# A change to a kernel

A Trainium2 kernel in raw Bass. Each change is traced through the code before it is run; then its result is given, and at the end why.

## The inputs

From the reference program:

~~~python
kernel_name = 'mk_dlrm_tower_d1_rec_r8_9b7a50'
~~~

The reference program's inputs, by name, type and shape:

~~~text
r_bottom_mlp_out: float32 [2048, 128]
ids: int32 [2048, 27]
tbl_0: float32 [1250, 128]
tbl_1: float32 [1250, 128]
tbl_2: float32 [125000, 128]
tbl_3: float32 [1250, 128]
tbl_4: float32 [1000, 128]
tbl_5: float32 [1250, 128]
tbl_6: float32 [12500, 128]
tbl_7: float32 [1000, 128]
tbl_8: float32 [1250, 128]
tbl_9: float32 [1000, 128]
tbl_10: float32 [1250, 128]
tbl_11: float32 [1000, 128]
tbl_12: float32 [1000, 128]
tbl_13: float32 [1250, 128]
tbl_14: float32 [1250, 128]
tbl_15: float32 [1000, 128]
tbl_16: float32 [1250, 128]
tbl_17: float32 [12500, 128]
tbl_18: float32 [12500, 128]
tbl_19: float32 [12500, 128]
tbl_20: float32 [1000, 128]
tbl_21: float32 [1250, 128]
tbl_22: float32 [12500, 128]
tbl_23: float32 [1250, 128]
tbl_24: float32 [1000, 128]
tbl_25: float32 [12500, 128]
tbl_26: float32 [12500, 128]
W_top1: float32 [607, 512]
b_top1: float32 [512]
W_top2: float32 [512, 256]
b_top2: float32 [256]
W_top3: float32 [256, 1]
~~~

## The kernel

This version passes the check below.

~~~python
from contextlib import ExitStack
import concourse.bass as bass
from concourse import mybir
F32 = mybir.dt.float32
F32R = mybir.dt.float32r
I32 = mybir.dt.int32
U32 = mybir.dt.uint32
ALU = mybir.AluOpType
ACT = mybir.ActivationFunctionType
P = 128
QUADS = 4
QS = P // QUADS
HALF = 2 * P
BANK = 512
BANKS = 5
SELECTED = 10
SPAN = 8
RING = 5
TILE_SLOTS = 2
STAGE = 3
def table_chunks(rows):
    chunks = -(-rows // P)
    while rows % chunks:
        chunks += 1
    return rows // chunks, chunks
def dlrm_tower(nc, bottom, ids, sel_ids, gather_tables, select_tables, w_top1, b_top1, w_top2, b_top2, w_top3, out):
    B, D = bottom.shape
    NGA, NSEL = len(gather_tables), len(select_tables)
    NF = NGA + NSEL
    HALVES = B // HALF
    TILES = 2 * HALVES
    PAIRS = NF * (NF - 1) // 2
    H1, H2 = w_top1.shape[1], w_top2.shape[1]
    M1, M2 = H1 // P, H2 // P
    QN = HALF // QUADS
    assert D == P and w_top1.shape[0] == D + PAIRS + D and NF < QS and M1 == 4 and M2 == 2
    NG = NF - 1
    PAIR_ROWS = [min(P, PAIRS - a) for a in range(0, PAIRS, P)]
    CH = len(PAIR_ROWS)
    X_ORDER = [CH] + list(reversed(range(CH)))
    X_ROWS = PAIR_ROWS + [D]
    PACKS = []
    for f in range(1, NF):
        k, g = f * (f - 1) // 2, 0
        while g < f:
            n = min(f - g, P - k % P)
            PACKS.append((f, g, n, k // P, k % P))
            k, g = k + n, g + n
    PACKS.sort(key=lambda pack: -pack[3])
    PACKS_OF = [len([pack for pack in PACKS if pack[3] == c]) for c in range(CH)]
    POOL_PACKS = PACKS[5::6]
    SP_PACKS, ACT_PACKS = [[pack for pack in PACKS if pack not in POOL_PACKS][n::2] for n in range(2)]
    POOL_PACKS_OF = [len([pack for pack in POOL_PACKS if pack[3] == c]) for c in range(CH)]
    assert CH == 3
    NGR = -(-NGA // 4)
    GROUPS = [list(range(g * NGA // NGR, (g + 1) * NGA // NGR)) for g in range(NGR)]
    shapes = sorted({t.shape[0] for t in select_tables})
    FOURS = []
    for rows in shapes:
        of_shape = [i for i in range(NSEL) if select_tables[i].shape[0] == rows]
        FOURS += [(of_shape[a:a + 4],) + table_chunks(rows) for a in range(0, len(of_shape), 4)]
    K = FOURS[0][1]
    assert all(k == K for _, k, _ in FOURS) and all(four[-1] - four[0] == len(four) - 1 for four, _, _ in FOURS)
    CHUNKS = [table_chunks(t.shape[0])[1] for t in select_tables]
    CHUNK_AT = [sum(CHUNKS[:i]) for i in range(NSEL)]
    TWOS = [(four[a:a + 2], k, chunks) for four, k, chunks in FOURS for a in range(0, len(four), 2)]
    TWOS = TWOS[:1] + TWOS[-1:] + TWOS[1:-2] + [([i], k, chunks) for four, k, chunks in TWOS[-2:-1] for i in four]
    TABLE_ORDER = [i for two, _, _ in TWOS for i in two]
    SETS = [TWOS] + [FOURS] * (HALVES - 1)
    ONEHOTS = [[(j, c) for j, (_, _, chunks) in enumerate(sets) for c in range(chunks)] for sets in SETS]
    OH_AT = [sum(len(one) for one in ONEHOTS[:h]) for h in range(HALVES + 1)]
    ROW_IDS = sorted({c for _, _, c in FOURS})
    ROW_AT = {c: sum(x for x in ROW_IDS if x < c) for c in ROW_IDS}
    GRAMS = P // QUADS // SPAN
    TWO = QUADS // 2
    SIDE = P // 2
    ROWS = SIDE + TWO * NF
    COLS = TWO * NG
    def rows_behind(h, j):
        if h:
            return range(NGR) if j == max(0, len(FOURS) - 2) else range(0)
        return range(j - 1, NGR if j == len(TWOS) - 1 else j) if 0 < j <= NGR else range(0)
    def bottom_behind(h):
        return max(0, len(FOURS) - 2) if h else len(TWOS) - 1
    assert len(TWOS) - 1 <= NGR
    SET_START = [four[0] for four, _, _ in TWOS]
    use, fill, used, upto = {}, {}, [0] * BANKS, {}
    def take(*key):
        n = use["next"] = use.get("next", -1) + 1
        use[key] = (n % BANKS, used[n % BANKS])
        used[n % BANKS] += 1
        if key[0] != "select" and key[:2] != ("mlp1", HALVES - 1):
            fill[key] = len(fill) + 1
    def take_mlp(h, *layers):
        for layer in layers:
            for m in range({"mlp1": 2, "mlp2": M2, "mlp3": 1}[layer]):
                take(layer, h, m)
    for h in range(HALVES):
        for j, (four, _, _) in enumerate(SETS[h]):
            for b in range(-(-len(four) // 2)):
                take("select", h, j, b)
            for g in rows_behind(h, j):
                take("rows", 2 * h, g)
            if j == bottom_behind(h):
                take("bottom", h)
        upto["gram", 2 * h] = list(used)
        if h > 1:
            take_mlp(h - 2, "mlp2", "mlp3")
        for g in range(NGR):
            take("rows", 2 * h + 1, g)
        upto["gram", 2 * h + 1] = list(used)
        if 0 < h < HALVES - 1:
            take_mlp(h - 1, "mlp1")
    take_mlp(HALVES - 2, "mlp1")
    take_mlp(HALVES - 1, "mlp1")
    take_mlp(HALVES - 2, "mlp2")
    for m in range(2):
        fill["mlp1", HALVES - 1, m] = len(fill) + 1
    take_mlp(HALVES - 2, "mlp3")
    take_mlp(HALVES - 1, "mlp2", "mlp3")
    ids_v = ids.rearrange("(n p) f -> p n f", p=P)
    bottom_v = bottom.rearrange("(m b p) d -> m p b d", b=HALF // P, p=P)
    out_v = out.rearrange("(m s t b) one -> m t s (b one)", s=QUADS, t=2, b=QS)
    grams = nc.dram_tensor("grams", [TILES, QUADS, NF, NG, QS], F32, kind="Internal").ap()
    with ExitStack() as ctx:
        def sb(name, shape, dt=F32):
            return ctx.enter_context(nc.sbuf_tensor(name, shape, dt))
        def sem(name):
            return ctx.enter_context(nc.semaphore(name))
        ident = sb("ident", [P, P])
        row_id = sb("row_id", [P, sum(ROW_IDS)], I32)
        ids_all = sb("ids_all", [P, TILES, NGA], I32)
        ids_bc = sb("ids_bc", [P, NSEL, HALF], I32)
        onehot = sb("onehot", [P, RING, 4 * HALF], F32R)
        tab_hi = sb("tab_hi", [P, sum(CHUNKS), D], F32R)
        tab_lo = sb("tab_lo", [P, sum(CHUNKS), D], F32R)
        emb = sb("emb", [P, TILE_SLOTS, NGA, D])
        embT = sb("embT", [P, 2, P, NF])
        inter = sb("inter", [P, COLS, QS])
        misc = sb("misc", [P, (CH + 2) * HALF])
        x_hi = sb("x_hi", [P, CH + 2, HALF], F32R)
        x_lo = sb("x_lo", [P, CH + 2, HALF], F32R)
        w1_hi = sb("w1_hi", [P, CH + 1, H1], F32R)
        w1_lo = sb("w1_lo", [P, CH + 1, H1], F32R)
        w2 = sb("w2", [P, M1, H2])
        w3 = sb("w3", [P, M2])
        b1 = sb("b1", [P, M1])
        b2 = sb("b2", [P, M2])
        h1 = sb("h1", [P, M1, HALF])
        h2 = sb("h2", [P, M2, HALF])
        packed = misc[:, 0:CH * HALF].rearrange("p (c n) -> p c n", c=CH)
        bot = misc[:, CH * HALF:(CH + 1) * HALF].rearrange("p (b d) -> p b d", d=D)
        y = misc[0:1, (CH + 1) * HALF:]
        longest, short = max(CHUNKS) * D, min(CHUNKS) * D
        stage = [inter[:, :, :].rearrange("p c n -> p (c n)"), h1[:, :, :].rearrange("p m n -> p (m n)"), misc]
        assert longest <= COLS * QS and longest <= (CH + 2) * HALF and D * (HALF // P) == HALF
        assert short <= M1 * HALF and all(CHUNKS[i] * D <= short for n, i in enumerate(TABLE_ORDER) if n % STAGE == 1)
        w1_raw = [h1[:, :, :].rearrange("p m n -> p (m n)").rearrange("p (c n) -> p c n", n=H1),
                  h2[:, :, :].rearrange("p (o m) n -> p o (m n)", o=1)]
        w1_bot = [packed[:, 0:2, :].rearrange("p c n -> p (c n)"), h2[:, :, :].rearrange("p m n -> p (m n)")]
        work = ctx.enter_context(nc.psum_tensor("work", [P, BANKS, BANK], F32))
        row_idf = ctx.enter_context(nc.psum_tensor("row_idf", [P, sum(ROW_IDS)], F32))
        gram = ctx.enter_context(nc.psum_tensor("gram", [P, 2, SPAN, SIDE], F32))
        ids_loaded = [sem("ids_loaded_first"), sem("ids_loaded_rest")]
        ids_bc_first = [sem(f"ids_bc_first_{j}") for j in range(len(TWOS))]
        ids_bc_loaded = sem("ids_bc_loaded")
        row_id_ready = sem("row_id_ready")
        row_idf_ready = sem("row_idf_ready")
        ident_zeroed = sem("ident_zeroed")
        ident_ready = sem("ident_ready")
        gram_zeroed = sem("gram_zeroed")
        table_staged = [sem(f"table_staged_{i}") for i in range(STAGE)]
        table_hi = sem("table_hi")
        table_lo = sem("table_lo")
        w1_bot_loaded = sem("w1_bot_loaded")
        w1_loaded = sem("w1_loaded")
        w1_bot_summed = sem("w1_bot_summed")
        w1_hi_ready = sem("w1_hi_ready")
        w1_split = sem("w1_split")
        weights_loaded = sem("weights_loaded")
        gathered = [[sem(f"gathered_{t}_{g}") for g in range(NGR)] for t in range(TILE_SLOTS)]
        onehot_ready = sem("onehot_ready")
        onehot_used = sem("onehot_used")
        filled = sem("filled")
        freed = [sem(f"freed_{b}") for b in range(BANKS)]
        grammed = sem("grammed")
        extracted = sem("extracted")
        stored = sem("stored")
        packs_loaded = [sem(f"packs_loaded_{c}") for c in range(CH)]
        packs_pool = [sem(f"packs_pool_{c}") for c in range(CH)]
        packed_hi_ready = sem("packed_hi_ready")
        packed_split = sem("packed_split")
        bot_loaded = sem("bot_loaded")
        bottom_hi_ready = sem("bottom_hi_ready")
        y_stored = sem("y_stored")
        block = ctx.enter_context(nc.Block())
        def bank(*key):
            return work[:, use[key][0], :]
        def is_filled(eng, *key):
            eng.wait_ge(filled, fill[key])
        def is_freed(eng, *key):
            eng.wait_ge(freed[use[key][0]], use[key][1] + 1)
        def freeing(*key):
            return freed[use[key][0]]
        def by_tile(*key):
            return bank(*key)[:, 0:HALF].rearrange("d (s t b) -> d t s b", s=QUADS, t=2)
        def load_packs(eng, h, packs, loaded):
            both = grams[2 * h:2 * h + 2].rearrange("t s f g n -> (t s) f g n")
            for f, g, n, c, k in packs:
                eng.dma_start(packed[k:k + n, c, :].rearrange("k (s n) -> k s n", s=2 * QUADS),
                              both[:, f, g:g + n, :].rearrange("s k n -> k s n")).then_inc(loaded[c], 16)
        @block.sync
        def _(sp):
            sp.dma_start(ids_all[:, 0:2, :], ids_v[:, 0:2, :]).then_inc(ids_loaded[0], 16)
            for n, i in enumerate(TABLE_ORDER):
                if n >= STAGE:
                    sp.wait_ge(table_lo, n - STAGE + 1)
                k, chunks = table_chunks(select_tables[i].shape[0])
                for part in (slice(0, k // 16 * 16), slice(k // 16 * 16, k)):
                    sp.dma_start(stage[n % STAGE][part, 0:chunks * D],
                                 select_tables[i].rearrange("(p c) d -> p (c d)", c=chunks)[part, :]).then_inc(table_staged[n % STAGE], 16)
                if i in SET_START:
                    j = SET_START.index(i)
                    two = slice(i, i + len(TWOS[j][0]))
                    sp.dma_start(ids_bc[:, two, :], sel_ids[0][:, two, :].to_broadcast([P, len(TWOS[j][0]), HALF])).then_inc(ids_bc_first[j], 16)
                if n == 3:
                    sp.dma_start(ids_all[:, 2:, :], ids_v[:, 2:, :]).then_inc(ids_loaded[1], 16)
            sp.wait_ge(table_lo, NSEL)
            sp.dma_start(bot[:, :, :], bottom_v[0]).then_inc(bot_loaded, 16)
            sp.wait_ge(w1_split, 1)
            for c, k in enumerate(PAIR_ROWS):
                sp.dma_start(w1_raw[c // 2][0:k, c % 2, :], w_top1[D + c * P:D + c * P + k, :]).then_inc(w1_loaded, 16)
            def store(t):
                sp.wait_ge(extracted, (t + 1) * GRAMS)
                for q in range(QUADS):
                    row, col = q // TWO * SIDE + q % TWO * NF, q % TWO * NG
                    sp.dma_start(grams[t, q, 1:NF, :, :], inter[row + 1:row + NF, col:col + NG, :]).then_inc(stored, 16)
                sp.wait_ge(stored, 16 * QUADS * (t + 1))
            for h in range(HALVES):
                if h + 1 < HALVES:
                    sp.wait_ge(onehot_ready, OH_AT[h + 1])
                    sp.dma_start(ids_bc[:, :, :], sel_ids[h + 1].to_broadcast([P, NSEL, HALF])).then_inc(ids_bc_loaded, 16)
                store(2 * h)
                if h + 1 < HALVES:
                    is_filled(sp, "bottom", h)
                    sp.dma_start(bot[:, :, :], bottom_v[h + 1]).then_inc(bot_loaded, 16)
                store(2 * h + 1)
                if h:
                    sp.wait_ge(packed_split, CH * h)
                load_packs(sp, h, PACKS if h + 1 < HALVES else SP_PACKS, packs_loaded)
            sp.wait_ge(y_stored, 16 * HALVES)
        @block.gpsimd
        def _(pool):
            for c in ROW_IDS:
                pool.iota(row_id[:, ROW_AT[c]:ROW_AT[c] + c], pattern=[[1, c]], base=0, channel_multiplier=c).then_inc(row_id_ready, 1)
            pool.wait_ge(ident_zeroed, 1)
            pool.affine_select(out=ident[:, :], in_=ident[:, :], compare_op=ALU.not_equal, fill=1.0,
                               base=0, pattern=[[-1, P]], channel_multiplier=1).then_inc(ident_ready, 1)
            pool.wait_ge(ids_loaded[0], 16)
            for t in range(TILES):
                if t == 2:
                    pool.wait_ge(ids_loaded[1], 16)
                for g, features in enumerate(GROUPS):
                    if t >= TILE_SLOTS:
                        is_filled(pool, "rows", t - TILE_SLOTS, g)
                    for f in features:
                        pool.indirect_dma_start(
                            out=emb[:, t % TILE_SLOTS, f, :], out_offset=None, in_=gather_tables[f],
                            in_offset=bass.IndirectOffsetOnAxis(ap=ids_all[:, t, f:f + 1].bitcast(U32), axis=0),
                        ).then_inc(gathered[t % TILE_SLOTS][g], 16)
            pool.wait_ge(packed_split, CH * (HALVES - 1))
            pool.wait_ge(stored, 16 * QUADS * TILES)
            load_packs(pool, HALVES - 1, POOL_PACKS, packs_pool)
        @block.tensor
        def _(pe):
            def take_bank(*key):
                b, n = use[key]
                if n:
                    pe.wait_ge(freed[b], n)
                return work[:, b, :]
            def select(h, j):
                four, k, chunks = SETS[h][j]
                banks = [take_bank("select", h, j, b) for b in range(-(-len(four) // 2))]
                for c in range(chunks):
                    at = OH_AT[h] + ONEHOTS[h].index((j, c))
                    pe.wait_ge(onehot_ready, at + 1)
                    for i, f in enumerate(four):
                        if h == 0 and c == 0:
                            pe.wait_ge(table_lo, TABLE_ORDER.index(f) + 1)
                        out = banks[i // 2][:, i % 2 * HALF:(i % 2 + 1) * HALF]
                        for part in (tab_hi, tab_lo):
                            mm = nc.tensor.matmul(out, part[0:k, CHUNK_AT[f] + c, :], onehot[0:k, at % RING, i * HALF:(i + 1) * HALF],
                                                  start=(c == 0 and i % 2 == 0 and part is tab_hi),
                                                  stop=(c == chunks - 1 and part is tab_lo), skip_group_check=True)
                    mm.then_inc(onehot_used, 1)
            def rows(t, groups):
                for g in groups:
                    features = GROUPS[g]
                    pe.wait_ge(gathered[t % TILE_SLOTS][g], (t // TILE_SLOTS + 1) * 16 * len(features))
                    out = take_bank("rows", t, g)
                    for j, f in enumerate(features):
                        last = nc.tensor.transpose(out[:, j * P:(j + 1) * P], emb[:, t % TILE_SLOTS, f, :], ident[:, :])
                    last.then_inc(filled, 1)
            def products(t, us):
                for b, n in enumerate(upto["gram", t]):
                    pe.wait_ge(freed[b], n)
                for u in us:
                    n = t * GRAMS + u
                    if n == 0:
                        pe.wait_ge(gram_zeroed, 1)
                    if n >= 2:
                        pe.wait_ge(extracted, n - 1)
                    for q in range(SPAN):
                        a = (u * SPAN + q) * QUADS
                        for side in range(2):
                            two = embT[:, t % 2, a + side * TWO:a + (side + 1) * TWO, :]
                            last = nc.tensor.matmul(gram[side * SIDE:side * SIDE + TWO * NF, n % 2, q, 0:COLS], two.rearrange("d s f -> d (s f)"),
                                                    two[:, :, 0:NG], start=True, stop=True)
                    last.then_inc(grammed, 1)
            def bottom_rows(h):
                pe.wait_ge(bot_loaded, (h + 1) * 16)
                out = take_bank("bottom", h)
                for b in range(HALF // P):
                    last = nc.tensor.transpose(out[:, b * P:(b + 1) * P], bot[:, b, :], ident[:, :])
                last.then_inc(filled, 1)
            def mlp1(h, chunks=X_ORDER):
                if h == 0:
                    pe.wait_ge(w1_split, 3)
                blocks = [(take_bank if X_ORDER[0] in chunks else bank)("mlp1", h, m // 2)[:, m % 2 * HALF:(m % 2 + 1) * HALF] for m in range(M1)]
                for c in chunks:
                    n = X_ORDER.index(c)
                    k, at = X_ROWS[c], c + h % 2 if c == CH else c
                    if c == CH:
                        is_freed(pe, "bottom", h)
                    else:
                        pe.wait_ge(packed_split, h * CH + n)
                    for m, out in enumerate(blocks):
                        cols = slice(m * P, (m + 1) * P)
                        nc.tensor.matmul(out, w1_hi[0:k, c, cols], x_hi[0:k, at, :], start=(n == 0 and m % 2 == 0), stop=False, skip_group_check=True)
                        nc.tensor.matmul(out, w1_hi[0:k, c, cols], x_lo[0:k, at, :], start=False, stop=False, skip_group_check=True)
                        last = nc.tensor.matmul(out, w1_lo[0:k, c, cols], x_hi[0:k, at, :], start=False, stop=(n == CH), skip_group_check=True)
                        if n == CH and m % 2:
                            last.then_inc(filled, 1)
            def mlp2(h):
                if h == 0:
                    pe.wait_ge(weights_loaded, 16 * 4)
                for m in range(M2):
                    out = take_bank("mlp2", h, m)[:, 0:HALF]
                    for c in range(M1):
                        if m == 0:
                            is_freed(pe, "mlp1", h, c // 2)
                        last = nc.tensor.matmul(out, w2[:, c, m * P:(m + 1) * P], h1[:, c, :], start=(c == 0), stop=(c == M1 - 1))
                    last.then_inc(filled, 1)
            def mlp3(h):
                out = take_bank("mlp3", h, 0)[0:1, 0:HALF]
                for c in range(M2):
                    is_freed(pe, "mlp2", h, c)
                    last = nc.tensor.matmul(out, w3[:, c:c + 1], h2[:, c, :], start=(c == 0), stop=(c == M2 - 1))
                last.then_inc(filled, 1)
            pe.wait_ge(ident_ready, 1)
            for h in range(HALVES):
                for j in range(len(SETS[h])):
                    select(h, j)
                    rows(2 * h, rows_behind(h, j))
                    if j == bottom_behind(h):
                        bottom_rows(h)
                if h > 1:
                    mlp2(h - 2)
                products(2 * h, range(GRAMS))
                if h > 1:
                    mlp3(h - 2)
                rows(2 * h + 1, range(NGR))
                if 0 < h < HALVES - 1:
                    mlp1(h - 1)
                products(2 * h + 1, range(GRAMS))
            mlp1(HALVES - 2)
            mlp1(HALVES - 1, X_ORDER[:1])
            mlp2(HALVES - 2)
            mlp1(HALVES - 1, X_ORDER[1:])
            mlp3(HALVES - 2)
            mlp2(HALVES - 1)
            mlp3(HALVES - 1)
        def rows_out(eng, copy, t, g):
            f, k = GROUPS[g][0], len(GROUPS[g])
            is_filled(eng, "rows", t, g)
            copy(embT[:, t % 2, :, f:f + k],
                 bank("rows", t, g)[:, 0:k * P].rearrange("d (f n) -> d n f", n=P)).then_inc(freeing("rows", t, g), 1)
        @block.vector
        def _(dve):
            dve.memset(ident[:, :], 0.0).then_inc(ident_zeroed, 1)
            dve.memset(gram[P // QUADS:SIDE, :, :, :], 0.0).then_inc(gram_zeroed, 1)
            dve.wait_ge(row_id_ready, len(ROW_IDS))
            nc.vector.tensor_copy(row_idf[:, :], row_id[:, :]).then_inc(row_idf_ready, 1)
            dve.wait_ge(row_idf_ready, 1)
            def split_table(n):
                i = TABLE_ORDER[n]
                rows = slice(CHUNK_AT[i], CHUNK_AT[i] + CHUNKS[i])
                dve.wait_ge(table_hi, n + 1)
                nc.vector.tensor_tensor(tab_lo[0:K, rows, :].rearrange("p c d -> p (c d)"), stage[n % STAGE][0:K, 0:CHUNKS[i] * D],
                                        tab_hi[0:K, rows, :].rearrange("p c d -> p (c d)").bitcast(F32), ALU.subtract).then_inc(table_lo, 1)
            def one_hot(h, n):
                j, c = ONEHOTS[h][n]
                four, k, chunks = SETS[h][j]
                at = OH_AT[h] + n
                if h == 0 and c == 0:
                    dve.wait_ge(ids_bc_first[j], 16)
                elif n == 0:
                    dve.wait_ge(ids_bc_loaded, 16 * h)
                if at >= RING:
                    dve.wait_ge(onehot_used, at - RING + 1)
                width = len(four) * HALF
                nc.vector.tensor_tensor(onehot[0:k, at % RING, 0:width],
                                        ids_bc[0:k, four[0]:four[-1] + 1, :].rearrange("p i n -> p (i n)"),
                                        row_idf[0:k, ROW_AT[chunks] + c:ROW_AT[chunks] + c + 1].to_broadcast([k, width]), ALU.is_equal).then_inc(onehot_ready, 1)
            def split_w1_bottom():
                dve.wait_ge(w1_bot_loaded, 32)
                nc.vector.tensor_tensor(w1_bot[0], w1_bot[0], w1_bot[1], ALU.add).then_inc(w1_bot_summed, 1)
                dve.wait_ge(w1_bot_summed, 1)
                nc.vector.tensor_copy(w1_hi[:, CH, :], w1_bot[0]).then_inc(w1_hi_ready, 1)
                dve.wait_ge(w1_hi_ready, 1)
                nc.vector.tensor_tensor(w1_lo[:, CH, :], w1_bot[0], w1_hi[:, CH, :].bitcast(F32), ALU.subtract).then_inc(w1_split, 1)
            def split_w1():
                dve.wait_ge(w1_loaded, 16 * CH)
                parts = [(PAIR_ROWS[1], slice(0, 2), w1_raw[0]), (PAIR_ROWS[2], slice(2, 3), w1_raw[1])]
                for k, cs, raw in parts:
                    nc.vector.tensor_copy(w1_hi[0:k, cs, :], raw[0:k, :, :]).then_inc(w1_hi_ready, 1)
                for n, (k, cs, raw) in enumerate(parts):
                    dve.wait_ge(w1_hi_ready, n + 2)
                    nc.vector.tensor_tensor(w1_lo[0:k, cs, :], raw[0:k, :, :], w1_hi[0:k, cs, :].bitcast(F32), ALU.subtract).then_inc(w1_split, 1)
            def relu_last(h, ms):
                for m in ms:
                    if m % 2 == 0:
                        is_filled(dve, "mlp1", h, m // 2)
                    last = nc.vector.tensor_scalar(h1[:, m, :], bank("mlp1", h, m // 2)[:, m % 2 * HALF:(m % 2 + 1) * HALF], b1[:, m:m + 1], 0.0, ALU.add, ALU.max)
                    if m % 2:
                        last.then_inc(freeing("mlp1", h, m // 2), 1)
            def relu2_last():
                h = HALVES - 2
                for m in range(M2):
                    is_filled(dve, "mlp2", h, m)
                    nc.vector.tensor_scalar(h2[:, m, :], bank("mlp2", h, m)[:, 0:HALF], b2[:, m:m + 1], 0.0, ALU.add, ALU.max).then_inc(freeing("mlp2", h, m), 1)
            def round_last(c):
                h, k = HALVES - 1, X_ROWS[c]
                is_filled(dve, "mlp1", h - 1, 1)
                dve.wait_ge(packs_loaded[c], 16 * (PACKS_OF[c] * (h + 1) - POOL_PACKS_OF[c]))
                dve.wait_ge(packs_pool[c], 16 * POOL_PACKS_OF[c])
                nc.vector.tensor_copy(x_hi[0:k, c, :], packed[0:k, c, :]).then_inc(packed_hi_ready, 1)
            def split_packed(h):
                for n, c in enumerate(X_ORDER[1:]):
                    if h + 1 == HALVES:
                        round_last(c)
                    k = X_ROWS[c]
                    dve.wait_ge(packed_hi_ready, h * CH + n + 1)
                    nc.vector.tensor_tensor(x_lo[0:k, c, :], packed[0:k, c, :], x_hi[0:k, c, :].bitcast(F32), ALU.subtract).then_inc(packed_split, 1)
            def split_bottom(h):
                at = CH + h % 2
                dve.wait_ge(bottom_hi_ready, h + 1)
                nc.vector.tensor_tensor(x_lo[:, at, :].rearrange("d (t s b) -> d t s b", t=2, s=QUADS), by_tile("bottom", h),
                                        x_hi[:, at, :].bitcast(F32).rearrange("d (t s b) -> d t s b", t=2, s=QUADS), ALU.subtract).then_inc(freeing("bottom", h), 1)
            tables = 0
            for h in range(HALVES):
                for n, (j, c) in enumerate(ONEHOTS[h]):
                    if h == 0 and c == 0:
                        for _ in TWOS[j][0]:
                            split_table(tables)
                            tables += 1
                    one_hot(h, n)
                if h == 0:
                    split_w1_bottom()
                split_bottom(h)
                if h:
                    split_packed(h - 1)
                for g in range(1, NGR, 2):
                    rows_out(dve, nc.vector.tensor_copy, 2 * h + 1, g)
                if h == 0:
                    split_w1()
            relu_last(HALVES - 2, range(M1))
            split_packed(HALVES - 1)
            relu2_last()
            relu_last(HALVES - 1, range(2, M1))
        @block.scalar
        def _(act):
            def round_tables(j):
                for i in TWOS[j][0]:
                    n, rows = TABLE_ORDER.index(i), slice(CHUNK_AT[i], CHUNK_AT[i] + CHUNKS[i])
                    act.wait_ge(table_staged[n % STAGE], 32 * (n // STAGE + 1))
                    nc.scalar.copy(tab_hi[0:K, rows, :].rearrange("p c d -> p (c d)"), stage[n % STAGE][0:K, 0:CHUNKS[i] * D]).then_inc(table_hi, 1)
            def load_weights():
                act.wait_ge(table_lo, NSEL)
                act.dma_start(w1_bot[0], w_top1[0:D, :]).then_inc(w1_bot_loaded, 16)
                act.dma_start(w1_bot[1], w_top1[D + PAIRS:, :]).then_inc(w1_bot_loaded, 16)
                act.dma_start(w2[:, :, :], w_top2.rearrange("(c p) n -> p c n", p=P)).then_inc(weights_loaded, 16)
                with nc.allow_non_contiguous_dma(reason="a few hundred elements"):
                    act.dma_start(w3[:, :], w_top3.rearrange("(c p) one -> p (c one)", p=P)).then_inc(weights_loaded, 16)
                    act.dma_start(b1[:, :], b_top1.rearrange("(c p) -> p c", p=P)).then_inc(weights_loaded, 16)
                    act.dma_start(b2[:, :], b_top2.rearrange("(c p) -> p c", p=P)).then_inc(weights_loaded, 16)
            def select_out(h, j):
                four, k, chunks = SETS[h][j]
                act.wait_ge(onehot_used, OH_AT[h] + max(x for x, one in enumerate(ONEHOTS[h]) if one[0] == j) + 1)
                for b in range(-(-len(four) // 2)):
                    two = four[2 * b:2 * b + 2]
                    f, n = NGA + two[0], len(two)
                    nc.scalar.copy(embT[:, :, :, f:f + n], bank("select", h, j, b)[:, 0:n * HALF].rearrange("d (f i p) -> d i p f", f=n, p=P)
                                   ).then_inc(freeing("select", h, j, b), 1)
            def extract(t, u):
                n = t * GRAMS + u
                act.wait_ge(grammed, n + 1)
                if t:
                    act.wait_ge(stored, 16 * QUADS * t)
                nc.scalar.copy(inter[0:ROWS, :, u * SPAN:(u + 1) * SPAN],
                               gram[0:ROWS, n % 2, :, 0:COLS].rearrange("f q g -> f g q")).then_inc(extracted, 1)
            def round_packed(h):
                if h:
                    is_filled(act, "mlp1", h - 1, 1)
                for c in X_ORDER[1:]:
                    k = X_ROWS[c]
                    act.wait_ge(packs_loaded[c], 16 * PACKS_OF[c] * (h + 1))
                    nc.scalar.copy(x_hi[0:k, c, :], packed[0:k, c, :]).then_inc(packed_hi_ready, 1)
            def round_bottom(h):
                is_filled(act, "bottom", h)
                if h > 1:
                    is_filled(act, "mlp1", h - 2, 1)
                nc.scalar.copy(x_hi[:, CH + h % 2, :].rearrange("d (t s b) -> d t s b", t=2, s=QUADS), by_tile("bottom", h)).then_inc(bottom_hi_ready, 1)
            def relu1(h):
                if h == 0:
                    act.wait_ge(weights_loaded, 16 * 4)
                for m in range(M1 if h + 1 < HALVES else 2):
                    if m % 2 == 0:
                        is_filled(act, "mlp1", h, m // 2)
                    last = nc.scalar.activation(h1[:, m, :], bank("mlp1", h, m // 2)[:, m % 2 * HALF:(m % 2 + 1) * HALF], ACT.Relu, bias=b1[:, m:m + 1])
                    if m % 2:
                        last.then_inc(freeing("mlp1", h, m // 2), 1)
            def relu2(h):
                for m in range(M2):
                    is_filled(act, "mlp2", h, m)
                    nc.scalar.activation(h2[:, m, :], bank("mlp2", h, m)[:, 0:HALF], ACT.Relu, bias=b2[:, m:m + 1]).then_inc(freeing("mlp2", h, m), 1)
            def result(h):
                is_filled(act, "mlp3", h, 0)
                if h:
                    act.wait_ge(y_stored, 16 * h)
                nc.scalar.copy(y[:, :], bank("mlp3", h, 0)[0:1, 0:HALF]).then_inc(freeing("mlp3", h, 0), 1)
                is_freed(act, "mlp3", h, 0)
                act.dma_start(out_v[h], y[:, :].rearrange("o (t s b) -> o t s b", t=2, s=QUADS)).then_inc(y_stored, 16)
            for h in range(HALVES):
                if h:
                    act.wait_ge(grammed, 2 * h * GRAMS)
                if h == 0:
                    round_tables(0)
                    round_tables(1)
                for j in range(len(SETS[h])):
                    select_out(h, j)
                    if h == 0:
                        if j + 2 < len(TWOS):
                            round_tables(j + 2)
                        elif j + 2 == len(TWOS):
                            load_weights()
                    for g in rows_behind(h, j):
                        rows_out(act, nc.scalar.copy, 2 * h, g)
                    if j == bottom_behind(h):
                        round_bottom(h)
                if h > 1:
                    relu2(h - 2)
                if h:
                    round_packed(h - 1)
                for u in range(GRAMS):
                    extract(2 * h, u)
                if h > 1:
                    result(h - 2)
                for g in range(0, NGR, 2):
                    rows_out(act, nc.scalar.copy, 2 * h + 1, g)
                if 0 < h < HALVES - 1:
                    relu1(h - 1)
                for u in range(GRAMS):
                    extract(2 * h + 1, u)
            last = HALVES - 1
            act.wait_ge(packed_split, CH * last)
            act.wait_ge(stored, 16 * QUADS * TILES)
            load_packs(act, HALVES - 1, ACT_PACKS, packs_loaded)
            relu1(last)
            result(last - 1)
            relu2(last)
            result(last)
NF = 27
D = 128
def kernel(**inputs):
    import numpy as _np
    import concourse.bacc as _bacc
    from concourse import mybir as _mybir
    from concourse.bass_utils import run_bass_kernel_spmd as _run
    nc = _bacc.Bacc("TRN2", target_bir_lowering=False, num_devices=1)
    arrays = {}
    def take(name, a):
        a = _np.ascontiguousarray(a)
        arrays[f"in_{name}"] = a
        return nc.dram_tensor(f"in_{name}", a.shape, _mybir.dt.from_np(a.dtype), kind="ExternalInput").ap()
    by_rows = sorted(range(NF), key=lambda f: (inputs[f"tbl_{f}"].shape[0], f))
    selected = sorted(by_rows[:SELECTED])
    gathered = sorted(by_rows[SELECTED:])
    order = gathered + selected
    w = _np.asarray(inputs["W_top1"])
    pairs = [(max(order[f], order[g]), min(order[f], order[g])) for f in range(NF) for g in range(f)]
    at = [D + a * (a - 1) // 2 + b for a, b in pairs]
    w = _np.concatenate([w[:D], w[_np.array(at)], w[D + len(at):]])
    ids = _np.asarray(inputs["ids"])
    ids = ids.reshape(-1, QUADS, HALF // P, QS, NF).transpose(0, 2, 3, 1, 4).reshape(ids.shape)
    sel_ids = ids[:, selected].reshape(-1, HALF, SELECTED).transpose(0, 2, 1)
    sel_ids = _np.concatenate([sel_ids, _np.zeros_like(sel_ids[:1])])[:, None]
    args = [take("bottom", inputs["r_bottom_mlp_out"]), take("ids", ids[:, gathered]), take("sel_ids", sel_ids),
            [take(f"tbl_{f}", inputs[f"tbl_{f}"]) for f in gathered],
            [take(f"tbl_{f}", inputs[f"tbl_{f}"]) for f in selected], take("W_top1", w)]
    args += [take(n, inputs[n]) for n in ("b_top1", "W_top2", "b_top2", "W_top3")]
    out = nc.dram_tensor("out_0", (ids.shape[0], 1), F32, kind="ExternalOutput").ap()
    dlrm_tower(nc, *args, out)
    r = _run(nc, [arrays], core_ids=[0])
    return r.results[0]["out_0"]
~~~

## The check

Each version is built for the chip and then run in the instruction-level simulator with its race detector on. The run must end, and the outputs must be finite and agree with the reference within bounds. A version can fail by a data race, a semaphore race, a deadlock, NaN or inf, wrong values, a read of memory that it has not written, or a refusal by the build. The simulator fills memory that was never written with NaN and refuses most reads of bytes that still belong to an earlier tile. The race detector takes semaphore waits and drains, with what follows from them, as order. Queue order serves between TensorE's matmuls and transposes, except in the row-tile case below; on another engine it does not order a compute instruction's write after an earlier compute instruction's read, whatever the distance. It also counts as data races, when nothing orders them, two engines on one PSUM bank and 32-partition quadrant, reads included; two matmuls from different row tiles of one tiling mode into one bank and quadrant; and two Pool instructions in which different Q7 cores both read or both write the same 16 partitions, the cores being counted from each operand's start partition. A wait on an engine's compute instruction covers its earlier compute instructions. Most reads of SBUF or PSUM bytes last written under another tensor's name are refused, padding included.

## Change 1, to the kernel above

~~~diff
--- before.py
+++ after.py
@@ -51,7 +51,7 @@
     POOL_PACKS = PACKS[5::6]
     SP_PACKS, ACT_PACKS = [[pack for pack in PACKS if pack not in POOL_PACKS][n::2] for n in range(2)]
     POOL_PACKS_OF = [len([pack for pack in POOL_PACKS if pack[3] == c]) for c in range(CH)]
-    assert CH == 3
+    assert CH == 3 and M1 == P // QUADS // SPAN
     NGR = -(-NGA // 4)
     GROUPS = [list(range(g * NGA // NGR, (g + 1) * NGA // NGR)) for g in range(NGR)]
     shapes = sorted({t.shape[0] for t in select_tables})
@@ -69,6 +69,10 @@
     SETS = [TWOS] + [FOURS] * (HALVES - 1)
     ONEHOTS = [[(j, c) for j, (_, _, chunks) in enumerate(sets) for c in range(chunks)] for sets in SETS]
     OH_AT = [sum(len(one) for one in ONEHOTS[:h]) for h in range(HALVES + 1)]
+    USED_AT = [OH_AT[h] + n for h in range(HALVES) for n, (j, c) in enumerate(ONEHOTS[h])
+               if n % 2 or n < 4 or c == SETS[h][j][2] - 1]
+    def uses_upto(at):
+        return len([one for one in USED_AT if one < at]) + 1
     ROW_IDS = sorted({c for _, _, c in FOURS})
     ROW_AT = {c: sum(x for x in ROW_IDS if x < c) for c in ROW_IDS}
     GRAMS = P // QUADS // SPAN
@@ -85,12 +89,23 @@
     assert len(TWOS) - 1 <= NGR
     SET_START = [four[0] for four, _, _ in TWOS]
     use, fill, used, upto = {}, {}, [0] * BANKS, {}
+    signals = []
+    def signalled(kind, n, g=0):
+        if kind == "rows" and 1 < n < TILES - 1:
+            return g == 1 or (g == NGR - 1 and n % 2 == 1)
+        if kind in ("mlp1", "mlp2"):
+            return n >= HALVES - 2
+        return kind != "mlp3" or n >= HALVES - 2
+    def fill_next(*key):
+        fill[key] = len(signals) + 1
+        if signalled(*key):
+            signals.append(key)
     def take(*key):
         n = use["next"] = use.get("next", -1) + 1
         use[key] = (n % BANKS, used[n % BANKS])
         used[n % BANKS] += 1
         if key[0] != "select" and key[:2] != ("mlp1", HALVES - 1):
-            fill[key] = len(fill) + 1
+            fill_next(*key)
     def take_mlp(h, *layers):
         for layer in layers:
             for m in range({"mlp1": 2, "mlp2": M2, "mlp3": 1}[layer]):
@@ -115,7 +130,7 @@
     take_mlp(HALVES - 1, "mlp1")
     take_mlp(HALVES - 2, "mlp2")
     for m in range(2):
-        fill["mlp1", HALVES - 1, m] = len(fill) + 1
+        fill_next("mlp1", HALVES - 1, m)
     take_mlp(HALVES - 2, "mlp3")
     take_mlp(HALVES - 1, "mlp2", "mlp3")
     ids_v = ids.rearrange("(n p) f -> p n f", p=P)
@@ -292,7 +307,8 @@
                             mm = nc.tensor.matmul(out, part[0:k, CHUNK_AT[f] + c, :], onehot[0:k, at % RING, i * HALF:(i + 1) * HALF],
                                                   start=(c == 0 and i % 2 == 0 and part is tab_hi),
                                                   stop=(c == chunks - 1 and part is tab_lo), skip_group_check=True)
-                    mm.then_inc(onehot_used, 1)
+                    if at in USED_AT:
+                        mm.then_inc(onehot_used, 1)
             def rows(t, groups):
                 for g in groups:
                     features = GROUPS[g]
@@ -300,7 +316,8 @@
                     out = take_bank("rows", t, g)
                     for j, f in enumerate(features):
                         last = nc.tensor.transpose(out[:, j * P:(j + 1) * P], emb[:, t % TILE_SLOTS, f, :], ident[:, :])
-                    last.then_inc(filled, 1)
+                    if signalled("rows", t, g):
+                        last.then_inc(filled, 1)
             def products(t, us):
                 for b, n in enumerate(upto["gram", t]):
                     pe.wait_ge(freed[b], n)
@@ -339,7 +356,7 @@
                         nc.tensor.matmul(out, w1_hi[0:k, c, cols], x_hi[0:k, at, :], start=(n == 0 and m % 2 == 0), stop=False, skip_group_check=True)
                         nc.tensor.matmul(out, w1_hi[0:k, c, cols], x_lo[0:k, at, :], start=False, stop=False, skip_group_check=True)
                         last = nc.tensor.matmul(out, w1_lo[0:k, c, cols], x_hi[0:k, at, :], start=False, stop=(n == CH), skip_group_check=True)
-                        if n == CH and m % 2:
+                        if n == CH and m % 2 and signalled("mlp1", h):
                             last.then_inc(filled, 1)
             def mlp2(h):
                 if h == 0:
@@ -350,13 +367,15 @@
                         if m == 0:
                             is_freed(pe, "mlp1", h, c // 2)
                         last = nc.tensor.matmul(out, w2[:, c, m * P:(m + 1) * P], h1[:, c, :], start=(c == 0), stop=(c == M1 - 1))
-                    last.then_inc(filled, 1)
+                    if signalled("mlp2", h):
+                        last.then_inc(filled, 1)
             def mlp3(h):
                 out = take_bank("mlp3", h, 0)[0:1, 0:HALF]
                 for c in range(M2):
                     is_freed(pe, "mlp2", h, c)
                     last = nc.tensor.matmul(out, w3[:, c:c + 1], h2[:, c, :], start=(c == 0), stop=(c == M2 - 1))
-                last.then_inc(filled, 1)
+                if signalled("mlp3", h):
+                    last.then_inc(filled, 1)
             pe.wait_ge(ident_ready, 1)
             for h in range(HALVES):
                 for j in range(len(SETS[h])):
@@ -407,7 +426,7 @@
                 elif n == 0:
                     dve.wait_ge(ids_bc_loaded, 16 * h)
                 if at >= RING:
-                    dve.wait_ge(onehot_used, at - RING + 1)
+                    dve.wait_ge(onehot_used, uses_upto(at - RING))
                 width = len(four) * HALF
                 nc.vector.tensor_tensor(onehot[0:k, at % RING, 0:width],
                                         ids_bc[0:k, four[0]:four[-1] + 1, :].rearrange("p i n -> p (i n)"),
@@ -496,7 +515,7 @@
                     act.dma_start(b2[:, :], b_top2.rearrange("(c p) -> p c", p=P)).then_inc(weights_loaded, 16)
             def select_out(h, j):
                 four, k, chunks = SETS[h][j]
-                act.wait_ge(onehot_used, OH_AT[h] + max(x for x, one in enumerate(ONEHOTS[h]) if one[0] == j) + 1)
+                act.wait_ge(onehot_used, uses_upto(OH_AT[h] + max(x for x, one in enumerate(ONEHOTS[h]) if one[0] == j)))
                 for b in range(-(-len(four) // 2)):
                     two = four[2 * b:2 * b + 2]
                     f, n = NGA + two[0], len(two)
@@ -521,18 +540,23 @@
                 if h > 1:
                     is_filled(act, "mlp1", h - 2, 1)
                 nc.scalar.copy(x_hi[:, CH + h % 2, :].rearrange("d (t s b) -> d t s b", t=2, s=QUADS), by_tile("bottom", h)).then_inc(bottom_hi_ready, 1)
-            def relu1(h):
+            def relu1(h, ms):
                 if h == 0:
                     act.wait_ge(weights_loaded, 16 * 4)
-                for m in range(M1 if h + 1 < HALVES else 2):
-                    if m % 2 == 0:
+                for m in ms:
+                    if not signalled("mlp1", h):
+                        act.wait_ge(grammed, (2 * h + 3) * GRAMS + 1)
+                    elif m % 2 == 0:
                         is_filled(act, "mlp1", h, m // 2)
                     last = nc.scalar.activation(h1[:, m, :], bank("mlp1", h, m // 2)[:, m % 2 * HALF:(m % 2 + 1) * HALF], ACT.Relu, bias=b1[:, m:m + 1])
                     if m % 2:
                         last.then_inc(freeing("mlp1", h, m // 2), 1)
-            def relu2(h):
-                for m in range(M2):
-                    is_filled(act, "mlp2", h, m)
+            def relu2(h, ms=range(M2)):
+                for m in ms:
+                    if signalled("mlp2", h):
+                        is_filled(act, "mlp2", h, m)
+                    else:
+                        act.wait_ge(grammed, 2 * (h + 2) * GRAMS + 1)
                     nc.scalar.activation(h2[:, m, :], bank("mlp2", h, m)[:, 0:HALF], ACT.Relu, bias=b2[:, m:m + 1]).then_inc(freeing("mlp2", h, m), 1)
             def result(h):
                 is_filled(act, "mlp3", h, 0)
@@ -558,25 +582,25 @@
                         rows_out(act, nc.scalar.copy, 2 * h, g)
                     if j == bottom_behind(h):
                         round_bottom(h)
-                if h > 1:
-                    relu2(h - 2)
                 if h:
                     round_packed(h - 1)
                 for u in range(GRAMS):
                     extract(2 * h, u)
+                    if h > 1 and u < M2:
+                        relu2(h - 2, [u])
                 if h > 1:
                     result(h - 2)
                 for g in range(0, NGR, 2):
                     rows_out(act, nc.scalar.copy, 2 * h + 1, g)
-                if 0 < h < HALVES - 1:
-                    relu1(h - 1)
                 for u in range(GRAMS):
                     extract(2 * h + 1, u)
+                    if 0 < h < HALVES - 1:
+                        relu1(h - 1, [u])
             last = HALVES - 1
             act.wait_ge(packed_split, CH * last)
             act.wait_ge(stored, 16 * QUADS * TILES)
             load_packs(act, HALVES - 1, ACT_PACKS, packs_loaded)
-            relu1(last)
+            relu1(last, range(2))
             result(last - 1)
             relu2(last)
             result(last)
~~~

### Trace

1. The diff, hunk by hunk.
   - The assert adds `M1 == P // QUADS // SPAN`.
   - `USED_AT` and `uses_upto` thin and renumber `onehot_used`.
   - `signals`, `signalled` and `fill_next` thin and renumber `filled`.
   - `take` and the late mlp1 numbering use `fill_next`.
   - The PE increments in `select`, `rows`, `mlp1`, `mlp2` and `mlp3` become conditional.
   - DVE `one_hot` and ACT `select_out` wait on `uses_upto`.
   - `relu1` and `relu2` take an `ms` argument and wait on `grammed` when their layer is unsignalled.
   - The ACT loop moves relu2 and relu1 in between the `extract` calls.
   - No buffer, shape or bank assignment changes.

2. Build names. P // QUADS // SPAN = 128 // 4 // 8 = 4 and M1 is 4, so the assert holds. In `SETS[h][j][2]` each entry is (list, k, chunks) in both TWOS and FOURS, so index 2 is chunks. `TILES` and `HALVES` precede `signalled`. `fill_next("bottom", h)` uses the default g. All of it evaluates.

3. `onehot_used` numbering. An index is signalled when n is odd, n < 4, or c is the last chunk of its set. `uses_upto(at)` counts signals below `at`, plus one. That is the number of the first signal at or after `at`. Local n = 0, 1, 2, 3 get increments 1 to 4. If n = 4 is not a last chunk it has none, and n = 5 gives 5, so `uses_upto(4)` = 5 means n = 5 is done, which covers 4. The PE guard `if at in USED_AT` sits in the c loop, outside the i loop, on the last matmul, as before. Count and increments agree.

4. Can DVE wait on a one-hot that it has not made? `one_hot` at index `at` waits for `at - 5` or, if that is unsignalled, `at - 4`. An unsignalled index has even n and is not its set's last, so the next index is odd and in the same set. `at - 4` was issued by DVE already. Being in the same set, it needs no new bank, has c > 0 and so has no `table_lo` wait. No cycle. The ring slot is overwritten only after its reader, because matmuls complete in program order on the PE, as the Trainium skill's TensorE page states.

5. `select_out` waits at a set's last chunk. That index is always signalled, so the number is its own. The embT copy reads a finished bank.

6. `filled` numbering. NGA = 17, NGR = 5. An unsignalled key gets the number of the next signal in take order. Does take order match PE order? Per h both go: select, rows(2h) and bottom in one loop over j; mlp2 and mlp3 of h-2; rows(2h+1); mlp1(h-1). The tail gives mlp1(HALVES-2), mlp2(HALVES-2), mlp1(HALVES-1), mlp3, mlp2, mlp3. The PE emits mlp1(HALVES-1)'s increments only in its later chunks, after mlp2(HALVES-2). They agree, and mlp1 increments at m = 1 and m = 3 match its two keys.

7. Even middle tile, t = 2h. Groups 0 and 1 meet the signal of g = 1; groups 2, 3 and 4 meet bottom(h). Does bottom(h) need a bank held by groups 2 to 4? It comes five takes after rows(2h, 0), so it needs group 0's bank. ACT frees that after the g = 1 signal, before it waits for group 2. Rows 1 to 4 reuse banks of earlier selects, which ACT freed at an earlier point of its order. `bot_loaded` for h hangs on `store(2h-2)` and bottom(h-1), both past. The waits resolve.

8. Odd middle tile, t = 2h+1. Groups 0 and 1 meet g = 1; 2 and 3 meet g = 4. Group 4 takes the bank five takes back, which for h > 1 is mlp3(h-2). ACT frees it in `result(h-2)`, ahead of its odd `rows_out`. For h = 1 it is an earlier select or bottom bank. DVE's g = 3 wait also needs only that. mlp1(h-1) then takes the banks of rows 0 and 1, freed off the g = 1 signal. No loop.

9. `result(h-2)` waits on unsignalled mlp3, so it meets rows(2h+1, 1). Could that transpose need mlp3's bank? Rows 0 and 1 use the banks of the last select set (or bottom); mlp3's bank is reached only at row 4. At h = HALVES-1 the next signal is rows(TILES-1, 0), and every group of that tile is signalled. The wait is met with no help from ACT.

10. Pool gathers. Tile t group g waits for rows(t-2, g)'s number: at most bottom for even, g = 4 for odd. Those depend on gathers of tile t-2, issued earlier on Pool. A later signal can only make the overwrite of `emb` later, so it stays safe.

11. `round_bottom(h)` and `round_packed(h-1)` wait on mlp1(h-2), unsignalled. That was run in PE iteration h-1 and the next signal is rows(2h, 1), which ACT has passed in `rows_out`. `x_hi` is rewritten only after its readers. `round_last` uses mlp1(HALVES-2), signalled.

12. `relu1(h-1, [u])` waits `grammed` >= (2(h-1)+3)*4+1 = (2h+1)*4+1, the first product of tile 2h+1. The PE issues mlp1(h-1) before it. For h = 1: 13, the first gram of tile 3. Does that product wait on mlp1's banks? `upto["gram", 2h+1]` is taken before `take_mlp(h - 1, "mlp1")`, so no. The preceding `extract(2h+1, 0)` already waits the same value.

13. `relu2(h-2, [u])` waits 2h*4+1, the first product of tile 2h; mlp2(h-2) is before it and `upto["gram", 2h]` excludes mlp2. mlp3(h-2) follows all four products; product 3 needs only `extract` 1, and relu2 m = 1 follows that extract. PE and ACT advance. Moving relu2 behind `round_packed` delays only banks taken by odd rows.

14. Overwrites. h2 is written after mlp3(h-3), and h1 for half h-1 after mlp2(h-2) in the same iteration; both readers precede the awaited gram on the PE. The w1 staging in h1 is read by DVE before `w1_split` 3, which mlp1(0) awaits, so the relu1(0) write is behind it. b1 has its `weights_loaded` wait. u runs 0 to 3 for relu1 and 0 to 1 for relu2, covering every m. The freed increments stay on m = 1 and m = 3.

15. relu1 and relu2 read `work` banks while the PE writes `gram`, which is another tensor in other banks; in the loop over h the PE re-enters a `work` bank only through `take_bank`. Clear.

16. Weighing. No fault was found. The riskiest access is relu1's read of the mlp1 bank with no `filled` signal of its own; `act.wait_ge(grammed, (2 * h + 3) * GRAMS + 1)` closes it, with mlp1 before `products(2 * h + 1, ...)` on the PE. A deadlock through an unsignalled key is the residual risk. The forecast is a pass.

Verdict before the run: it passes the check (chance of passing: 93 in 100).

### Result

The version passed the check. It also gave the right result on a Trainium2 chip.

## Why change 1 passed

A near version failed with a data race:

~~~text
PsumBankConflict: PSUM bank conflict (core 0): DVE READ(work) and the earlier PE WRITE(work) both use PSUM bank 0, partitions 0-31, and nothing orders them: the earlier instruction is PE instruction #979 and engine DVE is only synchronized with PE instructions through #973.
Prior Instruction I-2562 :  PE Matmult out=[dt.float32@work_set+256:[[2560, 128], [1, 128]]] in=[dt.float32@ident_set:[[128, 128], [1, 128]], dt.float32@emb_set+2816:[[4352, 128], [1, 128]]] start_tensor_calc=True stop_tensor_calc=True is_transpose=True tile_size=(128, 128) tile_position=(0, 0)  update:S[filled]++1
[cut]
~~~

From that version to this one:

~~~diff
--- before.py
+++ after.py
@@ -94,5 +94,5 @@
         if kind == "rows" and 1 < n < TILES - 1:
             return g == 1 or (g == NGR - 1 and n % 2 == 1)
-        if kind in ("mlp1",):
+        if kind in ("mlp1", "mlp2"):
             return n >= HALVES - 2
         return kind != "mlp3" or n >= HALVES - 2
@@ -368,5 +368,6 @@
                             is_freed(pe, "mlp1", h, c // 2)
                         last = nc.tensor.matmul(out, w2[:, c, m * P:(m + 1) * P], h1[:, c, :], start=(c == 0), stop=(c == M1 - 1))
-                    last.then_inc(filled, 1)
+                    if signalled("mlp2", h):
+                        last.then_inc(filled, 1)
             def mlp3(h):
                 out = take_bank("mlp3", h, 0)[0:1, 0:HALF]
@@ -374,5 +375,6 @@
                     is_freed(pe, "mlp2", h, c)
                     last = nc.tensor.matmul(out, w3[:, c:c + 1], h2[:, c, :], start=(c == 0), stop=(c == M2 - 1))
-                last.then_inc(filled, 1)
+                if signalled("mlp3", h):
+                    last.then_inc(filled, 1)
             pe.wait_ge(ident_ready, 1)
             for h in range(HALVES):
~~~

The easiest place to break is the agreement between `filled` numbers and increments. `fill_next` numbers a key `len(signals) + 1` and appends it only if `signalled(*key)`, so every PE increment must obey the same predicate. For mlp3 the line is `if signalled("mlp3", h):` before `last.then_inc(filled, 1)`. This rule comes from the code.

The near version's table already left early mlp3 out, yet the PE still incremented. Its mlp2 was counted and incremented, so that pair agreed. The surplus mlp3(h-2) increment supplied the value numbered for rows(2h+1, 1), and DVE's wait passed at mlp3.

The message fits. Offset 2816 in `emb_set` is 22 × 128, which is slot 1 (17 features), feature 5. With GROUPS sizes 3, 3, 4, 3, 4, that is the last transpose of group 1, one of DVE's groups. #979 minus the six transposes of groups 0 and 1 gives #973, likely mlp3's last matmul. The tile is likely 5, after mlp3(0); the message does not print it. In the passing version DVE's wait needs group 1's own increment.

The other thinned waits hold through PE program order, for example `act.wait_ge(grammed, (2 * h + 3) * GRAMS + 1)`, which waits for a product that the PE issues after mlp1.

The trace in hindsight. The forecast was right. Step 6 decided it by matching take order with PE order, and steps 7 to 9, 12 and 13 closed the cycles. Recounted: NGR 5, 13 for h = 1, 8h + 1 for relu2, the bank five takes back, and the extract that product 3 needs. But step 6 tested increments against keys only for mlp1; no step compares the mlp3 or mlp2 guard with `signalled`, and the mlp3 guard is where the near version failed. The pass settles the deadlock doubt of step 16 for these inputs, and the right result on the chip agrees.

To carry over. When increments of a shared, numbered semaphore are thinned, check for every producer kind that the numbering table and the emitted increment use the same condition; one surplus increment lets a later wait pass before its own producer.
